# A change to a kernel

A Trainium2 kernel in raw Bass. Each change is traced through the code before it is run; then its result is given, and at the end why.

## The inputs

The reference program's inputs, by name, type and shape:

~~~text
x: float32 [4, 512, 512]
ctx_2048: float32 [4, 512, 512]
g_xattn: float32 [1]
g_ffn: float32 [1]
L0_ffn_gamma: float32 [512]
L0_ffn_beta: float32 [512]
L0_ffn_mu: float32 [512, 16, 128]
L0_ffn_scale: float32 [1]
L0_ffn_W1: float32 [16, 512, 128]
L0_ffn_b1: float32 [16, 128]
L0_ffn_W2: float32 [16, 128, 512]
L0_ffn_b2: float32 [16, 512]
~~~

## The kernel

This version passes the check below. Parts that the changes do not touch are left out, as marked.

~~~python
from contextlib import ExitStack
import concourse.bass as bass
from concourse import mybir
ALU = mybir.AluOpType
ACT = mybir.ActivationFunctionType
AX_X = mybir.AxisListType.X
F32 = mybir.dt.float32
F32R = mybir.dt.float32r
F16 = mybir.dt.float16
BF16 = mybir.dt.bfloat16
I32 = mybir.dt.int32
P = 128
FP8_MAX = 448.0
ACT_EPS, W_EPS = 1e-4, 1e-6
LN_EPS, L2_EPS = 1e-5, 1e-12
EXP_MASK = 0x7F800000
UNIT = 2.0 ** 13
LOGIT_ROOM = 60.0
def flamingo_block(nc, x, ctx_w, g_xattn, g_ffn, gamma, beta, mu, scale, w1, b1, w2, b2, out):
    B, N, D = x.shape
    _, E, S = mu.shape
    H = w1.shape[2]
    KD = D // P
    NT = N // P
    G = 4
    NG = E // G
    W = G * S
    assert S == P and H == P and N == 512 and D == 512 and W == 512 and NG == 4 and NT == 4 and KD == 4
    x_rows = x.rearrange("b n d -> (b n) d")
# ... lines 30 to 35 left out
    with ExitStack() as es:
        def sb(name, shape, dt=F32):
            return es.enter_context(nc.sbuf_tensor(name, shape, dt))
        def sem(name):
            return es.enter_context(nc.semaphore(name))
        acc = [es.enter_context(nc.psum_tensor(f"acc{t}", [P, D], F32)) for t in range(NT)]
        ps_l = es.enter_context(nc.psum_tensor("ps_l", [P, N], F32))
        ps_zh = es.enter_context(nc.psum_tensor("ps_zh", [P, N], F32))
        ps_t = es.enter_context(nc.psum_tensor("ps_t", [P, N], F32))
        ps_y = es.enter_context(nc.psum_tensor("ps_y", [P, N], F32))
# ... lines 46 to 75 left out
        x1 = sb("x1", [P, NT, D])
# ... lines 77 to 95 left out
        with nc.sbuf_tensor("prod", [P, 2, D], F32) as prod:
# ... lines 97 to 100 left out
        with nc.sbuf_tensor("mu_raw", [P, KD, E * S], F32) as mu_raw, nc.sbuf_tensor("w1_raw", [P, KD, E * H], F32) as w1_raw:
# ... lines 102 to 113 left out
        x1_dram = nc.dram_tensor("x1_dram", [B * N, D], F32, kind="Internal").ap()
# ... lines 115 to 118 left out
        x_in = [sem(f"x_in{t}") for t in range(NT)]
        ctx_in = [sem(f"ctx_in{i}") for i in range(2)]
        x1_stored = [sem(f"x1_stored{t}") for t in range(NT)]
# ... lines 122 to 131 left out
        q_done, q_turned, q_copied = sem("q_done"), sem("q_turned"), sem("q_copied")
# ... lines 133 to 151 left out
        EARLY_BANKS = (ps_y, ps_l, ps_zh, ps_t)
        FIRST_Q = 3 * NT
        class Chain:
            def __init__(self, engine, semaphore, start=0):
                self.engine, self.semaphore, self.start, self.count = engine, semaphore, start, 0
            def then(self, instruction):
                self.count += 1
                instruction.then_inc(self.semaphore, 1)
                self.engine.wait_ge(self.semaphore, self.start + self.count)
        def hold(engine):
            engine.sem_inc(held, 1)
        def by_block(ap):
            return ap.rearrange("p (k c) -> p k c", c=P)
        def spread(ap, n=P):
            return ap.rearrange("p (k a) -> p k a", a=1).to_broadcast([P, 4, n])
        def flat(ap):
            return ap.rearrange("p a b -> p (a b)")
        def nth(b, t):
            return b * NT + t
        def nth_product(b, t, kb):
            return b * (NT * KD) + ((t // 2) * 2 * KD + 2 * kb + t % 2)
        def banks16(bank):
            return bank[:, 0:D // 2].bitcast(BF16)
        def u_view(u, par, t):
            return u[:, :].rearrange("p (a k n) -> p a k n", a=2, k=KD)[:, bass.ds(par, 1), :, t * P:(t + 1) * P].rearrange(
                "p a k n -> p (a k) n")
        block = es.enter_context(nc.Block())
        @block.sync
        def _(sp):
            def load_ctx(b, t, n, later):
                if later:
                    sp.wait_ge(q_done, n - 1)
                sp.dma_start(work[:, t % 2, 0, :], ctx_rows[bass.ds((b % B) * N + t * P, P), :]).then_inc(ctx_in[t % 2], 16)
            def load_x(b, t):
                sp.dma_start(x1[:, t, :], x_rows[bass.ds(b * N + t * P, P), :]).then_inc(x_in[t], 16)
            def store_x1(b, t):
                sp.wait_ge(prod_added, nth_product(b, t, KD - 1) + 1)
                sp.dma_start(x1_dram[bass.ds(b * N + t * P, P), :], x1[:, t, :]).then_inc(x1_stored[t], 16)
            def load_b1(n, g):
                if n is not None:
                    sp.wait_ge(hb_done, n)
                sp.dma_start(b1_bc[:, :], b1_flat[bass.ds(g * W, W)].partition_broadcast(P)).then_inc(b1_in, 16)
            def outputs(b):
                for t in range(NT):
                    sp.wait_ge(out_written[t], (b + 1) * 16)
                    sp.wait_ge(x1_stored[t], b * 16 + 16)
                    sp.dma_start(last[:, t, :], x1_dram[bass.ds(b * N + t * P, P), :]).then_inc(last_in[t], 16)
                for t in range(NT):
                    sp.wait_ge(out_ready, nth(b, t) + 1)
                    sp.dma_start(out_rows[bass.ds(b * N + t * P, P), :], last[:, t, :]).then_inc(out_written[t], 16)
            for t in range(NT):
                sp.sem_inc(out_written[t], 16)
# ... lines 204 to 207 left out
            for dst, src in ((gx, g_xattn), (gf, g_ffn), (sc_in, scale), (gam, gamma), (bet, beta)):
                sp.dma_start(dst[:, :], src.partition_broadcast(P)).then_inc(consts_in, 16)
            for k in range(KD):
                sp.dma_start(mu_raw[:, k, :], mu_dram[:, k]).then_inc(mu_in[k], 16)
                sp.dma_start(w1_raw[:, k, :].rearrange("p (c h) -> p c h", h=H), w1_dram[:, k]).then_inc(w1_in[k], 16)
            sp.dma_start(b2_raw, b2).then_inc(b2_in, 16)
            for t in range(2, NT):
                load_ctx(0, t, t, True)
            load_b1(None, 0)
            for t in range(NT):
                store_x1(0, t)
            sp.wait_ge(unit_turned, NT)
            for t in range(NT):
                load_ctx(1, t, 2 * NT + t, True)
            with sp.Fori(0, B - 1) as b:
                for t in range(NT):
                    sp.wait_ge(x1_stored[t], b * 16 + 16)
                    load_x(b + 1, t)
                load_b1(b * NG + 1, 1)
                load_b1(b * NG + 2, 2)
                store_x1(b + 1, 0)
# ... lines 229 to 231 left out
                store_x1(b + 1, 3)
                sp.wait_ge(unit_turned, nth(b + 1, NT - 1) + 1)
                n = b * (2 * NT) + (FIRST_Q + NT)
                load_ctx(b + 2, 0, n, True)
                load_ctx(b + 2, 1, n + 1, True)
                load_b1(b * NG + 4, 0)
                load_ctx(b + 2, 2, n + 2, True)
                load_ctx(b + 2, 3, n + 3, True)
                outputs(b)
# ... lines 241 to 243 left out
            for t in range(NT):
                sp.wait_ge(out_written[t], 16 * B + 16)
        @block.gpsimd
        def _(pool):
            def reduce_weights(b, t):
                w = t % 2
                pool.wait_ge(w_amax_done, nth(b, t) + 1)
                hold(pool)
                nc.gpsimd.partition_all_reduce(amax_all[:, w, :], amax[:, w, :], P, bass.bass_isa.ReduceOp.max).then_inc(w_amax_all, 1)
            def root(b, t, col_in, waits, col_out, exponent, done):
                w = t % 2
                pool.wait_ge(waits, nth(b, t) + 1)
                src = stat[:, w, 7:8] if col_in is None else norm[:, w, col_in:col_in + 1]
                nc.gpsimd.tensor_tensor(norm[:, w, col_out:col_out + 1], src, exponent, ALU.pow).then_inc(done, 1)
            def x_rstd(b, t):
                root(b, t, None, x_var_done, 0, mhalf[:, 0:1], x_rstd_done)
            def rstd1(b, t):
                root(b, t, None, var1_done, 1, mhalf[:, 0:1], rstd1_done)
            def rstd2(b, t):
                root(b, t, None, var2_done, 2, mhalf[:, 0:1], rstd2_done)
            def l2(b, t):
                root(b, t, 3, squares_done, 4, half[:, :], l2_done)
            def round_(n, w, link, first=False):
                a, m = work[:, w, 0, :], work[:, w, 1, :]
                pool.wait_ge(q_step_done, n + 1)
                link.then(nc.gpsimd.tensor_tensor(a, a, m, ALU.add))
                if not first:
                    pool.wait_ge(q_turned, n - 1)
                nc.gpsimd.tensor_tensor(q16[:, w, :], a, m, ALU.subtract).then_inc(q_done, 1)
            def add(b, t, kb):
                pool.wait_ge(prod_scaled, nth_product(b, t, kb) + 1)
                nc.gpsimd.tensor_tensor(x1[:, t, :], x1[:, t, :], prod[:, t % 2, :], ALU.add).then_inc(prod_added, 1)
            def affine(b, t, link):
                y = work[:, t % 2, 0, :]
                pool.wait_ge(ln_done, nth(b, t) + 1)
                link.then(nc.gpsimd.tensor_tensor(y, y, gam[:, :], ALU.mult))
                nc.gpsimd.tensor_tensor(y, y, bet[:, :], ALU.add).then_inc(affine_done, 1)
            def load_w2(b, e):
                hold(pool)
                pool.dma_start(w2_raw[:, :], w2_dram[:, e, :]).then_inc(w2_in, 16)
            def split_w2(b, e):
                i, s = b * E + e, e % 2
                pool.wait_ge(w2_in, i * 16 + 16)
                pool.wait_ge(f_done, i + 1)
                hold(pool)
                nc.gpsimd.tensor_scalar(w2_hi[:, s, :], w2_raw[:, :], 1.0, 1.0, ALU.mult, ALU.mult).then_inc(w2_half, 1)
                pool.wait_ge(w2_half, i + 1)
                nc.gpsimd.tensor_tensor(w2_lo[:, s, :], w2_raw[:, :], w2_hi[:, s, :].bitcast(F32), ALU.subtract).then_inc(w2_split, 1)
                pool.wait_ge(w2_split, i + 1)
                load_w2(b, (e + 1) % E)
# ... lines 294 to 313 left out
            pool.wait_ge(dve_w1, KD + 1)
            nc.gpsimd.partition_all_reduce(w1_unit[:, 1:2], w1_unit[:, 0:1], P, bass.bass_isa.ReduceOp.max).then_inc(w1_all_max, 1)
            pool.wait_ge(mu_clamped, 1)
            nc.gpsimd.tensor_tensor(mu_norm[:, 1, :], mu_norm[:, 0, :], mhalf[:, :], ALU.pow).then_inc(mu_rooted, 1)
# ... lines 318 to 332 left out
            def batch(b, aside):
# ... lines 334 to 337 left out
                        split_w2(b, e)
                    return
                x_rstd(b + 1, 0)
                x_rstd(b + 1, 1)
                split_w2(b, 0)
                split_w2(b, 1)
                x_rstd(b + 1, 2)
                round_(n_x, 0, link)
                round_(n_x + 1, 1, link)
                x_rstd(b + 1, 3)
                split_w2(b, 2)
                split_w2(b, 3)
                add(b + 1, 0, 0)
                round_(n_x + 2, 0, link)
                add(b + 1, 1, 0)
                round_(n_x + 3, 1, link)
                add(b + 1, 0, 1)
                add(b + 1, 1, 1)
                add(b + 1, 0, 2)
                split_w2(b, 4)
                split_w2(b, 5)
                add(b + 1, 1, 2)
                add(b + 1, 0, 3)
                split_w2(b, 6)
                add(b + 1, 1, 3)
                rstd1(b + 1, 0)
                add(b + 1, 2, 0)
                rstd1(b + 1, 1)
                add(b + 1, 3, 0)
                split_w2(b, 7)
                add(b + 1, 2, 1)
                rstd2(b + 1, 0)
                add(b + 1, 3, 1)
                add(b + 1, 2, 2)
                rstd2(b + 1, 1)
                add(b + 1, 3, 2)
                affine(b + 1, 0, link)
                add(b + 1, 2, 3)
                add(b + 1, 3, 3)
                affine(b + 1, 1, link)
                rstd1(b + 1, 2)
                l2(b + 1, 0)
                rstd1(b + 1, 3)
# ... lines 381 to 408 left out
        def _(act):
            def scale_blocks(n, w):
                act.wait_ge(q_scale_done, n + 1)
                a = work[:, w, 0, :]
                for kb in range(KD):
                    cols = slice(kb * P, (kb + 1) * P)
                    ins = nc.scalar.activation(a[:, cols], a[:, cols], ACT.Copy, scale=quant[:, w, kb:kb + 1])
                ins.then_inc(q_scaled, 1)
            def keep_w(n, t, bank):
                act.wait_ge(q_turned, n + 1)
                nc.scalar.activation(wT[:, :, t * P:(t + 1) * P], by_block(banks16(bank)), ACT.Copy).then_inc(q_copied, 1)
            def keep_x(n, t, bank):
                act.wait_ge(q_turned, n + 1)
                nc.scalar.activation(qT[:, t, :, :], by_block(banks16(bank)), ACT.Copy).then_inc(q_copied, 1)
            def squares(b, t):
                act.wait_ge(affine_done, nth(b, t) + 1)
                w = t % 2
                nc.scalar.activation(work[:, w, 1, :], work[:, w, 0, :], ACT.Square, accum_out=norm[:, w, 3:4]).then_inc(squares_done, 1)
            def unit(b, t):
                act.wait_ge(rl2_done, nth(b, t) + 1)
                w = t % 2
                nc.scalar.activation(work[:, w, 0, :], work[:, w, 0, :], ACT.Copy, scale=norm[:, w, 5:6]).then_inc(unit_done, 1)
            def keep_u(b, t, par, bank):
                act.wait_ge(unit_turned, nth(b, t) + 1)
                hold(act)
                nc.scalar.activation(u_view(uT_hi, par, t), by_block(bank[:, :]), ACT.Copy).then_inc(uT_hi_done, 1)
# ... lines 435 to 441 left out
            def split_y(i, j, par):
                act.wait_ge(y_done, i + j + 1)
                hold(act)
                nc.scalar.activation(y_hi[:, j, :], ps_y[:, :], ACT.Copy, scale=y_scale[:, bass.ds(par * NT + j, 1)]).then_inc(y_hi_done, 1)
            def split_e(i, j):
                act.wait_ge(t_done, i + j + 1)
                nc.scalar.activation(e_hi[:, j, :, :], ps_t[:, :].rearrange("p (t s) -> p t s", s=S), ACT.Copy).then_inc(e_hi_done, 1)
            def split_z(i, j):
                act.wait_ge(z_done, i + j + 1)
                nc.scalar.activation(z_hi[:, :], ps_zh[:, :], ACT.Copy).then_inc(z_hi_done, 1)
            def group(b, g, follows, par, aside):
                i = b * E + g * G
                aside(g, "s")
                act.wait_ge(hb_done, b * NG + g + 1)
                nc.scalar.activation(hn[:, :, :], hn[:, :, :], ACT.Gelu).then_inc(gelu_done, 1)
                aside(g, "h")
                for j in range(G):
                    if follows and j == 0:
                        exp(i + G, 0, True)
                        split_y(i + G, 0, par)
                        aside(g, "y-")
                    split_z(i, j)
                    if follows and j + 1 < G:
                        exp(i + G, j + 1, True)
                    aside(g, f"z{j}")
                    if follows and j + 1 < G:
                        split_y(i + G, j + 1, par)
                    aside(g, f"y{j}")
                    if follows:
                        split_e(i + G, j)
                    aside(g, f"e{j}")
            def batch(b, follows):
                n_x, n_w = b * (2 * NT) + FIRST_Q, b * (2 * NT) + (FIRST_Q + NT)
                this, after = b % 2, (b + 1) % 2
                def aside(g, at):
                    if not follows:
                        return
                    at = (g, at)
                    if at == (0, "y0"):
                        scale_blocks(n_x, 0)
                        scale_blocks(n_x + 1, 1)
                    elif at == (0, "y1"):
                        keep_x(n_x, 0, ps_l)
                    elif at == (0, "e1"):
                        keep_x(n_x + 1, 1, ps_y)
                    elif at == (0, "z2"):
                        scale_blocks(n_x + 2, 0)
                        scale_blocks(n_x + 3, 1)
                    elif at == (1, "s"):
                        keep_x(n_x + 2, 2, ps_y)
                    elif at == (1, "h"):
                        keep_x(n_x + 3, 3, ps_t)
                    elif at == (2, "h"):
                        squares(b + 1, 0)
                    elif at == (2, "y-"):
                        squares(b + 1, 1)
                    elif at == (2, "z0"):
                        unit(b + 1, 0)
                        unit(b + 1, 1)
                    elif at == (2, "y0"):
                        keep_u(b + 1, 0, after, ps_l)
                    elif at == (2, "e0"):
                        keep_u(b + 1, 1, after, ps_y)
                    elif at == (2, "y1"):
                        squares(b + 1, 2)
                    elif at == (2, "e1"):
                        squares(b + 1, 3)
                    elif at == (2, "z2"):
                        unit(b + 1, 2)
                        unit(b + 1, 3)
                    elif at == (2, "y2"):
                        keep_u(b + 1, 2, after, ps_l)
                    elif at == (2, "e2"):
                        keep_u(b + 1, 3, after, ps_y)
                    elif at == (3, "z0"):
                        scale_blocks(n_w, 0)
                        scale_blocks(n_w + 1, 1)
                    elif at == (3, "y1"):
                        keep_w(n_w, 0, ps_l)
                        scale_blocks(n_w + 2, 0)
                        scale_blocks(n_w + 3, 1)
                    elif at == (3, "e1"):
                        keep_w(n_w + 1, 1, ps_y)
                    elif at == (3, "y2"):
                        keep_w(n_w + 2, 2, ps_l)
                    elif at == (3, "e2"):
                        keep_w(n_w + 3, 3, ps_y)
                for g in range(NG):
                    group(b, g, follows or g < NG - 1, after if g == NG - 1 else this, aside)
            act.wait_ge(consts_in, 16 * 5)
# ... lines 532 to 570 left out
        def _(dve):
            def statistics(src, w, link, done):
                link.then(nc.vector.bn_stats(stat[:, w, 0:6], src))
                hold(dve)
                link.then(nc.vector.bn_aggr(stat[:, w, 6:8], stat[:, w, 0:6]))
                nc.vector.tensor_scalar(stat[:, w, 7:8], stat[:, w, 7:8], LN_EPS, None, ALU.add).then_inc(done, 1)
            def standardise(dst, src, w, col, waits, n):
                dve.wait_ge(waits, n + 1)
                return nc.vector.tensor_scalar(dst, src, stat[:, w, 6:7], norm[:, w, col:col + 1], ALU.subtract, ALU.mult)
            def w_amax(b, t):
                dve.wait_ge(ctx_in[t % 2], b * 32 + (t // 2) * 16 + 16)
                nc.vector.tensor_reduce(amax[:, t % 2, :], by_block(work[:, t % 2, 0, :]), AX_X, ALU.max,
                                        apply_absolute_value=True).then_inc(w_amax_done, 1)
            def w_scale(b, t, n, link):
                w = t % 2
                dve.wait_ge(w_amax_all, nth(b, t) + 1)
                link.then(nc.vector.tensor_scalar(w_dequant[:, :, t], amax_all[:, w, :], W_EPS, 1.0 / FP8_MAX, ALU.max, ALU.mult))
                nc.vector.reciprocal(quant[:, w, :], w_dequant[:, :, t]).then_inc(q_scale_done, 1)
            def x_stats(b, t, link):
                dve.wait_ge(x_in[t], b * 16 + 16)
                statistics(x1[:, t, :], t % 2, link, x_var_done)
            def x_scale(b, t, n, link, first=False):
                w = t % 2
                a = work[:, w, 0, :]
                dve.wait_ge(q_done, n - 1)
                link.then(standardise(a, x1[:, t, :], w, 0, x_rstd_done, nth(b, t)))
                link.then(nc.vector.tensor_reduce(amax[:, w, :], by_block(a), AX_X, ALU.max, apply_absolute_value=True))
                link.then(nc.vector.tensor_scalar(x_dequant[:, t, :], amax[:, w, :], ACT_EPS, 1.0 / FP8_MAX, ALU.max, ALU.mult))
                link.then(nc.vector.reciprocal(quant[:, w, :], x_dequant[:, t, :]))
                nc.vector.tensor_scalar(x_dequant[:, t, :], x_dequant[:, t, :], tgx[:, :], None, ALU.mult).then_inc(q_scale_done, 1)
            def step(n, w, link):
                a, m = work[:, w, 0, :], work[:, w, 1, :]
                dve.wait_ge(q_scaled, n + 1)
                link.then(nc.vector.tensor_scalar(m.bitcast(I32), a.bitcast(I32), EXP_MASK, None, ALU.bitwise_and))
                nc.vector.tensor_scalar(m, m, 2.0 ** -6, 1.5 * 2.0 ** 20, ALU.max, ALU.mult).then_inc(q_step_done, 1)
            def dequants(t, link):
                link.then(nc.vector.tensor_tensor(dequant[:, t % 2, :, :], spread(x_dequant[:, t, :], NT), w_dequant[:, :, :], ALU.mult))
            def scale_product(b, t, kb, bank, first=False):
                n, w = nth_product(b, t, kb), t % 2
                dve.wait_ge(prod_done, n + 1)
                if not first:
                    dve.wait_ge(prod_added, n - 1)
                nc.vector.tensor_tensor(by_block(prod[:, w, :]), by_block(bank[:, :]), spread(dequant[:, w, kb, :]), ALU.mult).then_inc(prod_scaled, 1)
            def stats1(b, t, link):
                dve.wait_ge(prod_added, nth_product(b, t, KD - 1) + 1)
                statistics(x1[:, t, :], t % 2, link, var1_done)
            def stats2(b, t, link):
                y = work[:, t % 2, 0, :]
                if t >= 2:
                    dve.wait_ge(unit_turned, nth(b, t) - 1)
                link.then(standardise(y, x1[:, t, :], t % 2, 1, rstd1_done, nth(b, t)))
                statistics(y, t % 2, link, var2_done)
            def layernorm(b, t):
                y = work[:, t % 2, 0, :]
                standardise(y, y, t % 2, 2, rstd2_done, nth(b, t)).then_inc(ln_done, 1)
            def rl2(b, t, par, link):
                w = t % 2
                dve.wait_ge(l2_done, nth(b, t) + 1)
                link.then(nc.vector.tensor_scalar(norm[:, w, 4:5], norm[:, w, 4:5], L2_EPS, None, ALU.max))
                link.then(nc.vector.tensor_scalar(y_scale[:, bass.ds(par * NT + t, 1)], norm[:, w, 4:5], w1_unit[:, 4:5], None, ALU.mult))
                link.then(nc.vector.reciprocal(norm[:, w, 5:6], norm[:, w, 4:5]))
                nc.vector.tensor_scalar(norm[:, w, 5:6], norm[:, w, 5:6], UNIT, None, ALU.mult).then_inc(rl2_done, 1)
            def split_u(b, t, par, bank):
                dve.wait_ge(uT_hi_done, nth(b, t) + 1)
                nc.vector.tensor_tensor(u_view(uT_lo, par, t), by_block(bank[:, :]), u_view(uT_hi, par, t), ALU.subtract).then_inc(uT_lo_done, 1)
            def split_y(i, j, par):
                dve.wait_ge(y_hi_done, i + j + 1)
                nc.vector.scalar_tensor_tensor(y_lo[:, j, :], ps_y[:, :], y_scale[:, bass.ds(par * NT + j, 1)], y_hi[:, j, :].bitcast(F32),
                                               ALU.mult, ALU.subtract).then_inc(y_lo_done, 1)
            def split_z(i, j):
                dve.wait_ge(z_hi_done, i + j + 1)
                nc.vector.tensor_tensor(z_lo[:, :], ps_zh[:, :], z_hi[:, :].bitcast(F32), ALU.subtract).then_inc(z_lo_done, 1)
# ... lines 643 to 655 left out
            def group(b, g, follows, par, aside):
                i, n = b * E + g * G, b * NG + g + 1
                aside(g, "s")
                dve.wait_ge(exp_done, i + G)
                nc.vector.reciprocal(rden[:, :], den[:, :]).then_inc(rden_done, 1)
                dve.wait_ge(rden_done, n)
                dve.wait_ge(h_done, n)
                nc.vector.tensor_tensor(hn[:, :, :], by_block(ps_zh[:, :]), spread(rden[:, :]), ALU.mult).then_inc(hn_done, 1)
                dve.wait_ge(hn_done, n)
                dve.wait_ge(b1_in, n * 16)
                nc.vector.tensor_tensor(hn[:, :, :], hn[:, :, :], by_block(b1_bc[:, :]), ALU.add).then_inc(hb_done, 1)
                dve.wait_ge(gelu_done, n)
                nc.vector.tensor_copy(h_hi[:, :, :], hn[:, :, :]).then_inc(h_hi_done, 1)
                dve.wait_ge(h_hi_done, n)
                nc.vector.tensor_tensor(h_lo[:, :, :], hn[:, :, :], h_hi[:, :, :].bitcast(F32), ALU.subtract).then_inc(h_lo_done, 1)
                aside(g, "h")
                if follows:
                    split_y(i + G, 0, par)
                for j in range(G):
                    split_z(i, j)
                    if follows and j + 1 < G:
                        split_eT(i + G, j, True)
                    aside(g, f"z{j}")
                    if follows and j + 1 < G:
                        split_y(i + G, j + 1, par)
                    aside(g, f"y{j}")
                    if follows:
                        split_e(i + G, (g + 1) % NG * G, j, par)
                        if j + 1 == G:
                            split_eT(i + G, j, True)
                    aside(g, f"e{j}")
            def batch(b, follows):
# ... lines 688 to 690 left out
                def aside(g, at):
                    at = (g, at)
                    if at == (NG - 1, "z1"):
                        dve.wait_ge(mass_turned, b + 1)
                        nc.vector.tensor_copy(massT_hi[:, :], ps_t[0:E, :]).then_inc(mass_split, 1)
                        dve.wait_ge(mass_split, b * 2 + 1)
                        nc.vector.tensor_tensor(massT_lo[:, :], ps_t[0:E, :], massT_hi[:, :].bitcast(F32), ALU.subtract).then_inc(mass_split, 1)
                    if not follows:
                        return
                    if at == (0, "s"):
                        x_stats(b + 1, 0, link)
                        x_stats(b + 1, 1, link)
                    elif at == (0, "z0"):
                        x_scale(b + 1, 0, n_x, link)
                        x_scale(b + 1, 1, n_x + 1, link)
                    elif at == (0, "e0"):
                        step(n_x, 0, link)
                        step(n_x + 1, 1, link)
                    elif at == (0, "z1"):
                        x_stats(b + 1, 2, link)
                        x_stats(b + 1, 3, link)
                    elif at == (0, "e1"):
                        x_scale(b + 1, 2, n_x + 2, link)
                        x_scale(b + 1, 3, n_x + 3, link)
                    elif at == (0, "z2"):
                        dequants(0, link)
                        dequants(1, link)
                        scale_product(b + 1, 0, 0, ps_t)
                    elif at == (0, "y2"):
                        step(n_x + 2, 0, link)
                        step(n_x + 3, 1, link)
                        scale_product(b + 1, 1, 0, ps_l)
                    elif at == (0, "e2"):
                        scale_product(b + 1, 0, 1, ps_y)
                    elif at == (0, "e3"):
                        scale_product(b + 1, 1, 1, ps_y)
                        scale_product(b + 1, 0, 2, ps_l)
                    elif at == (1, "z0"):
                        scale_product(b + 1, 1, 2, ps_t)
                    elif at == (1, "y0"):
                        scale_product(b + 1, 0, 3, ps_l)
                    elif at == (1, "e0"):
                        scale_product(b + 1, 1, 3, ps_y)
                        stats1(b + 1, 0, link)
                        dequants(2, link)
                        dequants(3, link)
                    elif at == (1, "z1"):
                        scale_product(b + 1, 2, 0, ps_t)
                        stats1(b + 1, 1, link)
                    elif at == (1, "y1"):
                        scale_product(b + 1, 3, 0, ps_l)
                    elif at == (1, "e1"):
                        scale_product(b + 1, 2, 1, ps_y)
                        stats2(b + 1, 0, link)
                    elif at == (1, "z2"):
                        scale_product(b + 1, 3, 1, ps_t)
                    elif at == (1, "y2"):
                        scale_product(b + 1, 2, 2, ps_l)
                        stats2(b + 1, 1, link)
                    elif at == (1, "e2"):
                        scale_product(b + 1, 3, 2, ps_y)
                    elif at == (1, "e3"):
                        layernorm(b + 1, 0)
                        scale_product(b + 1, 2, 3, ps_y)
                        scale_product(b + 1, 3, 3, ps_l)
                    elif at == (2, "s"):
                        layernorm(b + 1, 1)
                        stats1(b + 1, 2, link)
                    elif at == (2, "h"):
                        stats1(b + 1, 3, link)
                    elif at == (2, "z0"):
                        rl2(b + 1, 0, after, link)
# ... lines 763 to 799 left out
                for g in range(NG):
                    if g == NG - 1:
                        dve.wait_ge(e_sum_done, b * E + E)
                        nc.vector.tensor_copy(mass_sum[:, :, :], mass[:, bass.ds(this * NT, NT), :]).then_inc(mass_sum_done, 1)
                        nc.vector.tensor_reduce(z_row[:, :], mass[:, bass.ds(this * NT, NT), :], AX_X, ALU.add).then_inc(zr_done, 1)
                        dve.wait_ge(zr_done, b * 3 + 1)
# ... lines 806 to 897 left out
        def _(pe):
# ... lines 899 to 906 left out
            def turn_q(n, w, bank):
                pe.wait_ge(q_done, n + 1)
                for kb in range(KD):
                    ins = nc.tensor.transpose(banks16(bank)[:, kb * P:(kb + 1) * P], q16[:, w, kb * P:(kb + 1) * P], ident16[:, :])
                ins.then_inc(q_turned, 1)
            def product(b, t, kb, bank, n_q):
                pe.wait_ge(q_copied, n_q)
                nc.tensor.matmul(bank[:, :], qT[:, t, kb, :], wT[:, kb, :], start=True, stop=True).then_inc(prod_done, 1)
# ... lines 915 to 920 left out
            def u_base(par):
                pe.reg_mov(u_reg, par * (KD * N))
                return pe.snap(u_reg, min_val=0, max_val=KD * N)
            def logits(i, j, g, par):
                cols = bass.ds(g * W + j * S, S)
                base = u_base(par)
                three(ps_l[:, :], [(mu_hi[:, k, cols], mu_lo[:, k, cols], uT_hi[:, bass.ds(base + k * N, N)],
                                    uT_lo[:, bass.ds(base + k * N, N)]) for k in range(KD)]).then_inc(l_done, 1)
            def project(i, j, g, par):
                cols = bass.ds(g * W, W)
                base = u_base(par)
                three(ps_y[:, :], [(uT_hi[:, bass.ds(base + (k * N + j * P), P)], uT_lo[:, bass.ds(base + (k * N + j * P), P)],
                                    w1_hi[:, k, cols], w1_lo[:, k, cols]) for k in range(KD)]).then_inc(y_done, 1)
            def turn(i, j):
                pe.wait_ge(exp_done, i + j + 1)
                for t in range(NT):
                    ins = nc.tensor.transpose(ps_t[:, t * P:(t + 1) * P], eT[:, j, t * P:(t + 1) * P], ident[:, :])
                ins.then_inc(t_done, 1)
# ... lines 939 to 945 left out
            def combine(i, j, n):
                if j == 0:
                    pe.wait_ge(h_lo_done, n)
                else:
                    pe.wait_ge(z_lo_done, i + j)
                pe.wait_ge(eT_lo_done, i + j + 1)
                three(ps_zh[:, :], [(h_hi[:, j, :], h_lo[:, j, :], eT_hi[:, j, :], eT_lo[:, j, :])]).then_inc(z_done, 1)
            def expand(i, j, first=False):
                pe.wait_ge(z_lo_done, i + j + 1)
                pe.wait_ge(w2_split, i + j + 1)
                for t in range(NT):
                    rows = slice(t * P, (t + 1) * P)
                    ins = three(acc[t][:, :], [(z_hi[:, rows], z_lo[:, rows], w2_hi[:, j % 2, :], w2_lo[:, j % 2, :])], start=first,
                                stop=False, check=False)
                ins.then_inc(f_done, 1)
            def batch(b, follows):
                n_x, n_w = b * (2 * NT) + FIRST_Q, b * (2 * NT) + (FIRST_Q + NT)
                this, after = b % 2, (b + 1) % 2
                plan = {
                    (0, "c1"): ("x", 0), (0, "b1"): ("x", 1), (0, "a2"): ("p", 0, 0), (0, "c2"): ("p", 1, 0), (0, "b2"): ("p", 0, 1),
                    (0, "b3"): ("p", 1, 1), (0, "c3"): ("p", 0, 2),
                    (1, "bs"): ("x", 2), (1, "as"): ("x", 3), (1, "a0"): ("p", 1, 2), (1, "c0"): ("p", 0, 3), (1, "b0"): ("p", 1, 3),
                    (1, "a1"): ("p", 2, 0), (1, "c1"): ("p", 3, 0), (1, "b1"): ("p", 2, 1), (1, "a2"): ("p", 3, 1), (1, "c2"): ("p", 2, 2),
                    (1, "b2"): ("p", 3, 2), (1, "b3"): ("p", 2, 3), (1, "c3"): ("p", 3, 3),
                    (2, "c0"): ("u", 0), (2, "b0"): ("u", 1), (2, "c2"): ("u", 2), (2, "b2"): ("u", 3),
                    (3, "c1"): ("w", 0), (3, "b1"): ("w", 1), (3, "c2"): ("w", 2), (3, "b2"): ("w", 3),
                } if follows else {}
                plan[(3, "a1")] = ("m",)
                bank_of = {"a": ps_t, "b": ps_y, "c": ps_l}
                def read(g, place):
                    what = plan.get((g % NG, place))
                    if what is None:
                        return
                    kind = what[0]
                    if kind == "x":
                        pe.wait_ge(q_copied, n_x + what[1] + 1)
                    elif kind == "w":
                        pe.wait_ge(q_copied, n_w + what[1] + 1)
                    elif kind == "p":
                        pe.wait_ge(prod_scaled, nth_product(b + 1, what[1], what[2]) + 1)
                    elif kind == "u":
                        pe.wait_ge(uT_lo_done, nth(b + 1, what[1]) + 1)
                    else:
                        pe.wait_ge(mass_split, b * 2 + 2)
                def aside(g, place, i):
                    what = plan.get((g, place))
                    if what is None:
                        return
                    kind, bank = what[0], bank_of[place[0]]
                    j = 0 if place[1] == "s" else int(place[1])
                    if place[0] == "a":
                        pe.wait_ge(e_sum_done, i + j if follows else i)
                    elif place[0] == "c":
                        pe.wait_ge(exp_done, i + min(j + 2, G))
                    elif place != "bs":
                        pe.wait_ge(y_lo_done, i + min(j + 2, G))
                    if place == "bs":
                        read(g - 1, "b3")
                    if place == "a0":
                        read(g, "as")
                    if place == "b3":
                        read(g, "b2")
                    if place == "c3":
                        read(g, "c2")
                    if kind == "x":
                        turn_q(n_x + what[1], what[1] % 2, bank)
                    elif kind == "w":
                        turn_q(n_w + what[1], what[1] % 2, bank)
                    elif kind == "p":
                        product(b + 1, what[1], what[2], bank, n_x + (what[1] + 1 if g == 0 else NT))
                    elif kind == "u":
                        turn_u(b + 1, what[1], bank)
                    else:
                        pe.wait_ge(mass_sum_done, b + 1)
                        for t in range(NT):
                            ins = nc.tensor.transpose(ps_t[0:E, t * P:(t + 1) * P], mass_sum[:, t, :], ident[:, :])
                        ins.then_inc(mass_turned, 1)
                for g in range(NG):
# ... lines 1024 to 1029 left out
                    if more:
                        if g > 0:
                            read(g - 1, "c3")
                        if g == NG - 1:
                            pe.wait_ge(uT_lo_done, b * NT + 2 * NT)
                        pe.wait_ge(exp_done, i + G)
                        logits(i + G, 0, nxt, par)
                        if g > 0:
                            read(g - 1, "b3")
                        read(g, "bs")
                        pe.wait_ge(y_lo_done, i + G)
                        project(i + G, 0, nxt, par)
                    for j in range(G):
                        combine(i, j, n)
                        if more and j + 1 < G:
                            pe.wait_ge(exp_done, i + G + j + 1)
                            if j >= 1:
                                read(g, f"c{j - 1}")
                            logits(i + G, j + 1, nxt, par)
                        if j + 1 < G:
                            aside(g, f"a{j}", i + G)
                        if more and j + 1 < G:
                            pe.wait_ge(y_lo_done, i + G + j + 1)
                            if j >= 1:
                                read(g, f"b{j - 1}")
                            project(i + G, j + 1, nxt, par)
                        if j + 1 < G:
                            aside(g, f"c{j}", i + G)
                        if j + 1 < G:
                            expand(i, j, first=(g == 0 and j == 0))
                        aside(g, f"b{j}", i + G)
                        if more:
                            if j >= 1:
                                pe.wait_ge(e_sum_done, i + G + j)
# ... lines 1064 to 1067 left out
                            turn(i + G, j)
                        if j + 1 == G:
                            aside(g, f"c{j}", i + G)
                            expand(i, j)
                pe.wait_ge(mass_split, b * 2 + 2)
                for t in range(NT):
                    rows = slice(t * P, (t + 1) * P)
# ... lines 1075 to 1077 left out
            for n in range(2 * NT):
                if n >= 2:
                    pe.wait_ge(q_copied, n - 1)
                turn_q(n, n % 2, (ps_t, ps_y)[n % 2])
            pe.wait_ge(ones_done, 1)
# ... lines 1083 to 1093 left out
            for t in range(0, NT, 2):
                for kb in range(KD):
                    for i in (t, t + 1):
# ... lines 1097 to 1099 left out
                        else:
                            pe.wait_ge(q_copied, 2 * NT)
                        if t and kb < 2:
                            pe.wait_ge(uT_lo_done, t)
# ... lines 1104 to 1131 left out
_INS = ["x", "ctx_2048", "g_xattn", "g_ffn", "L0_ffn_gamma", "L0_ffn_beta", "L0_ffn_mu", "L0_ffn_scale",
        "L0_ffn_W1", "L0_ffn_b1", "L0_ffn_W2", "L0_ffn_b2"]
def kernel(**inputs):
# ... lines 1135 to 1140 left out
    for name in _INS:
        a = _np.ascontiguousarray(inputs[name])
        arrays[f"in_{name}_dram"] = a
        args.append(nc.dram_tensor(f"in_{name}_dram", a.shape, _mybir.dt.from_np(a.dtype), kind="ExternalInput").ap())
    args.append(nc.dram_tensor("out_dram", arrays["in_x_dram"].shape, _mybir.dt.float32, kind="ExternalOutput").ap())
# ... lines 1146 to 1149 left out
~~~

## The check

Each version is built for the chip and then run in the instruction-level simulator with its race detector on. The run must end, and the outputs must be finite and agree with the reference within bounds. A version can fail by a data race, a semaphore race, a deadlock, NaN or inf, wrong values, a read of memory that it has not written, or a refusal by the build. The simulator fills memory that was never written with NaN and refuses most reads of bytes that still belong to an earlier tile.

## Change 1, to the kernel above

~~~diff
--- before.py
+++ after.py
@@ -183,7 +183,7 @@
                     sp.wait_ge(q_done, n - 1)
                 sp.dma_start(work[:, t % 2, 0, :], ctx_rows[bass.ds((b % B) * N + t * P, P), :]).then_inc(ctx_in[t % 2], 16)
             def load_x(b, t):
-                sp.dma_start(x1[:, t, :], x_rows[bass.ds(b * N + t * P, P), :]).then_inc(x_in[t], 16)
+                sp.dma_start(x1[:, t, :], x_rows[bass.ds((b % B) * N + t * P, P), :]).then_inc(x_in[t], 16)
             def store_x1(b, t):
                 sp.wait_ge(prod_added, nth_product(b, t, KD - 1) + 1)
                 sp.dma_start(x1_dram[bass.ds(b * N + t * P, P), :], x1[:, t, :]).then_inc(x1_stored[t], 16)
@@ -194,6 +194,7 @@
             def outputs(b):
                 for t in range(NT):
                     sp.wait_ge(out_written[t], (b + 1) * 16)
+                    hold(sp)
                     sp.wait_ge(x1_stored[t], b * 16 + 16)
                     sp.dma_start(last[:, t, :], x1_dram[bass.ds(b * N + t * P, P), :]).then_inc(last_in[t], 16)
                 for t in range(NT):
@@ -219,10 +220,9 @@
             sp.wait_ge(unit_turned, NT)
             for t in range(NT):
                 load_ctx(1, t, 2 * NT + t, True)
+                sp.wait_ge(x1_stored[t], 16)
+                load_x(1, t)
             with sp.Fori(0, B - 1) as b:
-                for t in range(NT):
-                    sp.wait_ge(x1_stored[t], b * 16 + 16)
-                    load_x(b + 1, t)
                 load_b1(b * NG + 1, 1)
                 load_b1(b * NG + 2, 2)
                 store_x1(b + 1, 0)
@@ -234,6 +234,9 @@
                 n = b * (2 * NT) + (FIRST_Q + NT)
                 load_ctx(b + 2, 0, n, True)
                 load_ctx(b + 2, 1, n + 1, True)
+                for t in range(NT):
+                    sp.wait_ge(x1_stored[t], b * 16 + 32)
+                    load_x(b + 2, t)
                 load_b1(b * NG + 4, 0)
                 load_ctx(b + 2, 2, n + 2, True)
                 load_ctx(b + 2, 3, n + 3, True)
@@ -338,14 +341,14 @@
                         split_w2(b, e)
                     return
                 x_rstd(b + 1, 0)
+                split_w2(b, 0)
                 x_rstd(b + 1, 1)
-                split_w2(b, 0)
                 split_w2(b, 1)
-                x_rstd(b + 1, 2)
                 round_(n_x, 0, link)
                 round_(n_x + 1, 1, link)
+                split_w2(b, 2)
+                x_rstd(b + 1, 2)
                 x_rstd(b + 1, 3)
-                split_w2(b, 2)
                 split_w2(b, 3)
                 add(b + 1, 0, 0)
                 round_(n_x + 2, 0, link)
@@ -353,28 +356,28 @@
                 round_(n_x + 3, 1, link)
                 add(b + 1, 0, 1)
                 add(b + 1, 1, 1)
-                add(b + 1, 0, 2)
                 split_w2(b, 4)
                 split_w2(b, 5)
+                add(b + 1, 0, 2)
                 add(b + 1, 1, 2)
+                split_w2(b, 6)
                 add(b + 1, 0, 3)
-                split_w2(b, 6)
                 add(b + 1, 1, 3)
                 rstd1(b + 1, 0)
                 add(b + 1, 2, 0)
                 rstd1(b + 1, 1)
+                split_w2(b, 7)
                 add(b + 1, 3, 0)
-                split_w2(b, 7)
+                rstd2(b + 1, 0)
                 add(b + 1, 2, 1)
-                rstd2(b + 1, 0)
                 add(b + 1, 3, 1)
+                rstd2(b + 1, 1)
                 add(b + 1, 2, 2)
-                rstd2(b + 1, 1)
+                affine(b + 1, 0, link)
                 add(b + 1, 3, 2)
-                affine(b + 1, 0, link)
                 add(b + 1, 2, 3)
+                affine(b + 1, 1, link)
                 add(b + 1, 3, 3)
-                affine(b + 1, 1, link)
                 rstd1(b + 1, 2)
                 l2(b + 1, 0)
                 rstd1(b + 1, 3)
@@ -477,15 +480,16 @@
                     if not follows:
                         return
                     at = (g, at)
-                    if at == (0, "y0"):
+                    if at == (0, "z0"):
                         scale_blocks(n_x, 0)
+                    elif at == (0, "y0"):
                         scale_blocks(n_x + 1, 1)
                     elif at == (0, "y1"):
                         keep_x(n_x, 0, ps_l)
                     elif at == (0, "e1"):
                         keep_x(n_x + 1, 1, ps_y)
+                        scale_blocks(n_x + 2, 0)
                     elif at == (0, "z2"):
-                        scale_blocks(n_x + 2, 0)
                         scale_blocks(n_x + 3, 1)
                     elif at == (1, "s"):
                         keep_x(n_x + 2, 2, ps_y)
@@ -522,10 +526,10 @@
                         scale_blocks(n_w + 3, 1)
                     elif at == (3, "e1"):
                         keep_w(n_w + 1, 1, ps_y)
-                    elif at == (3, "y2"):
-                        keep_w(n_w + 2, 2, ps_l)
                     elif at == (3, "e2"):
-                        keep_w(n_w + 3, 3, ps_y)
+                        keep_w(n_w + 2, 2, ps_y)
+                    elif at == (3, "e3"):
+                        keep_w(n_w + 3, 3, ps_l)
                 for g in range(NG):
                     group(b, g, follows or g < NG - 1, after if g == NG - 1 else this, aside)
             act.wait_ge(consts_in, 16 * 5)
@@ -699,64 +703,67 @@
                         return
                     if at == (0, "s"):
                         x_stats(b + 1, 0, link)
+                    elif at == (0, "h"):
                         x_stats(b + 1, 1, link)
+                        x_scale(b + 1, 0, n_x, link)
                     elif at == (0, "z0"):
-                        x_scale(b + 1, 0, n_x, link)
                         x_scale(b + 1, 1, n_x + 1, link)
+                    elif at == (0, "y0"):
+                        step(n_x, 0, link)
                     elif at == (0, "e0"):
-                        step(n_x, 0, link)
                         step(n_x + 1, 1, link)
                     elif at == (0, "z1"):
                         x_stats(b + 1, 2, link)
                         x_stats(b + 1, 3, link)
+                    elif at == (0, "y1"):
+                        x_scale(b + 1, 2, n_x + 2, link)
                     elif at == (0, "e1"):
-                        x_scale(b + 1, 2, n_x + 2, link)
                         x_scale(b + 1, 3, n_x + 3, link)
                     elif at == (0, "z2"):
                         dequants(0, link)
                         dequants(1, link)
                         scale_product(b + 1, 0, 0, ps_t)
+                        step(n_x + 2, 0, link)
                     elif at == (0, "y2"):
-                        step(n_x + 2, 0, link)
+                        scale_product(b + 1, 1, 0, ps_l)
                         step(n_x + 3, 1, link)
-                        scale_product(b + 1, 1, 0, ps_l)
                     elif at == (0, "e2"):
                         scale_product(b + 1, 0, 1, ps_y)
                     elif at == (0, "e3"):
-                        scale_product(b + 1, 1, 1, ps_y)
-                        scale_product(b + 1, 0, 2, ps_l)
+                        scale_product(b + 1, 1, 1, ps_l)
                     elif at == (1, "z0"):
-                        scale_product(b + 1, 1, 2, ps_t)
+                        scale_product(b + 1, 0, 2, ps_t)
                     elif at == (1, "y0"):
-                        scale_product(b + 1, 0, 3, ps_l)
+                        scale_product(b + 1, 1, 2, ps_l)
                     elif at == (1, "e0"):
-                        scale_product(b + 1, 1, 3, ps_y)
+                        scale_product(b + 1, 0, 3, ps_y)
+                    elif at == (1, "z1"):
+                        scale_product(b + 1, 1, 3, ps_t)
                         stats1(b + 1, 0, link)
                         dequants(2, link)
                         dequants(3, link)
-                    elif at == (1, "z1"):
-                        scale_product(b + 1, 2, 0, ps_t)
+                    elif at == (1, "y1"):
+                        scale_product(b + 1, 2, 0, ps_l)
                         stats1(b + 1, 1, link)
-                    elif at == (1, "y1"):
-                        scale_product(b + 1, 3, 0, ps_l)
                     elif at == (1, "e1"):
-                        scale_product(b + 1, 2, 1, ps_y)
+                        scale_product(b + 1, 3, 0, ps_y)
+                    elif at == (1, "z2"):
+                        scale_product(b + 1, 2, 1, ps_t)
                         stats2(b + 1, 0, link)
-                    elif at == (1, "z2"):
-                        scale_product(b + 1, 3, 1, ps_t)
                     elif at == (1, "y2"):
-                        scale_product(b + 1, 2, 2, ps_l)
+                        scale_product(b + 1, 3, 1, ps_l)
+                    elif at == (1, "e2"):
+                        scale_product(b + 1, 2, 2, ps_y)
                         stats2(b + 1, 1, link)
-                    elif at == (1, "e2"):
-                        scale_product(b + 1, 3, 2, ps_y)
                     elif at == (1, "e3"):
                         layernorm(b + 1, 0)
+                        scale_product(b + 1, 3, 2, ps_l)
+                        layernorm(b + 1, 1)
+                    elif at == (2, "s"):
                         scale_product(b + 1, 2, 3, ps_y)
-                        scale_product(b + 1, 3, 3, ps_l)
-                    elif at == (2, "s"):
-                        layernorm(b + 1, 1)
+                        scale_product(b + 1, 3, 3, ps_t)
+                    elif at == (2, "h"):
                         stats1(b + 1, 2, link)
-                    elif at == (2, "h"):
                         stats1(b + 1, 3, link)
                     elif at == (2, "z0"):
                         rl2(b + 1, 0, after, link)
@@ -963,12 +970,13 @@
                 this, after = b % 2, (b + 1) % 2
                 plan = {
                     (0, "c1"): ("x", 0), (0, "b1"): ("x", 1), (0, "a2"): ("p", 0, 0), (0, "c2"): ("p", 1, 0), (0, "b2"): ("p", 0, 1),
-                    (0, "b3"): ("p", 1, 1), (0, "c3"): ("p", 0, 2),
-                    (1, "bs"): ("x", 2), (1, "as"): ("x", 3), (1, "a0"): ("p", 1, 2), (1, "c0"): ("p", 0, 3), (1, "b0"): ("p", 1, 3),
-                    (1, "a1"): ("p", 2, 0), (1, "c1"): ("p", 3, 0), (1, "b1"): ("p", 2, 1), (1, "a2"): ("p", 3, 1), (1, "c2"): ("p", 2, 2),
-                    (1, "b2"): ("p", 3, 2), (1, "b3"): ("p", 2, 3), (1, "c3"): ("p", 3, 3),
+                    (0, "c3"): ("p", 1, 1),
+                    (1, "bs"): ("x", 2), (1, "as"): ("x", 3), (1, "a0"): ("p", 0, 2), (1, "c0"): ("p", 1, 2), (1, "b0"): ("p", 0, 3),
+                    (1, "a1"): ("p", 1, 3), (1, "c1"): ("p", 2, 0), (1, "b1"): ("p", 3, 0), (1, "a2"): ("p", 2, 1), (1, "c2"): ("p", 3, 1),
+                    (1, "b2"): ("p", 2, 2), (1, "c3"): ("p", 3, 2),
+                    (2, "bs"): ("p", 2, 3), (2, "as"): ("p", 3, 3),
                     (2, "c0"): ("u", 0), (2, "b0"): ("u", 1), (2, "c2"): ("u", 2), (2, "b2"): ("u", 3),
-                    (3, "c1"): ("w", 0), (3, "b1"): ("w", 1), (3, "c2"): ("w", 2), (3, "b2"): ("w", 3),
+                    (3, "c1"): ("w", 0), (3, "b1"): ("w", 1), (3, "b2"): ("w", 2), (3, "c3"): ("w", 3),
                 } if follows else {}
                 plan[(3, "a1")] = ("m",)
                 bank_of = {"a": ps_t, "b": ps_y, "c": ps_l}
@@ -1000,11 +1008,9 @@
                     elif place != "bs":
                         pe.wait_ge(y_lo_done, i + min(j + 2, G))
                     if place == "bs":
-                        read(g - 1, "b3")
+                        read(g - 1, "b2")
                     if place == "a0":
                         read(g, "as")
-                    if place == "b3":
-                        read(g, "b2")
                     if place == "c3":
                         read(g, "c2")
                     if kind == "x":
@@ -1035,29 +1041,25 @@
                         pe.wait_ge(exp_done, i + G)
                         logits(i + G, 0, nxt, par)
                         if g > 0:
-                            read(g - 1, "b3")
+                            read(g - 1, "b2")
                         read(g, "bs")
                         pe.wait_ge(y_lo_done, i + G)
                         project(i + G, 0, nxt, par)
                     for j in range(G):
                         combine(i, j, n)
+                        if j + 1 < G:
+                            aside(g, f"a{j}", i + G)
                         if more and j + 1 < G:
                             pe.wait_ge(exp_done, i + G + j + 1)
                             if j >= 1:
                                 read(g, f"c{j - 1}")
                             logits(i + G, j + 1, nxt, par)
-                        if j + 1 < G:
-                            aside(g, f"a{j}", i + G)
-                        if more and j + 1 < G:
                             pe.wait_ge(y_lo_done, i + G + j + 1)
                             if j >= 1:
                                 read(g, f"b{j - 1}")
                             project(i + G, j + 1, nxt, par)
                         if j + 1 < G:
                             aside(g, f"c{j}", i + G)
-                        if j + 1 < G:
-                            expand(i, j, first=(g == 0 and j == 0))
-                        aside(g, f"b{j}", i + G)
                         if more:
                             if j >= 1:
                                 pe.wait_ge(e_sum_done, i + G + j)
@@ -1068,7 +1070,9 @@
                             turn(i + G, j)
                         if j + 1 == G:
                             aside(g, f"c{j}", i + G)
-                            expand(i, j)
+                        expand(i, j, first=(g == 0 and j == 0))
+                        if j + 1 < G:
+                            aside(g, f"b{j}", i + G)
                 pe.wait_ge(mass_split, b * 2 + 2)
                 for t in range(NT):
                     rows = slice(t * P, (t + 1) * P)
~~~

### Trace

**Step 1. The diff, hunk by hunk.**
- `load_x`: source row wraps with `b % B`; touches `x1`, `x_in`.
- `outputs`: adds `hold(sp)`, an increment of `held`.
- SP: `load_x(1, t)` moves before the loop; `load_x(b + 2, t)` moves into it after `x1_stored[t]` reaches `b*16+32`.
- Pool: `split_w2`, `x_rstd`, `add`, `rstd`, `affine` reordered.
- ACT: `scale_blocks` moved earlier; `keep_w(n_w+2)` now reads ps_y at (3,e2), and `keep_w(n_w+3)` reads ps_l at (3,e3).
- DVE: statistics, scales, steps and products moved between asides and banks.
- PE plan: the b3 places vanish; (2,bs) and (2,as) are new; w2 sits on b2 (ps_y) and w3 on c3 (ps_l).
- PE `aside` and `read`: b2 replaces b3.
- PE loop: aside a before `logits`, `turn` before `expand`, aside b last.

**Step 2. Does the early `load_x` overwrite live data?** In trip b, SP has passed `unit_turned >= nth(b+1,3)+1`, so `stats2` of all four tiles of batch b+1 is over. The wait `x1_stored[t] >= b*16+32` is that batch's full store: batch 0 gives 16, batch 1 gives 32. At b=0, x1 takes batch 2. At b=B-2 the index is B, wrapped to 0, so the address is in range; the extra 16 on `x_in` meets no printed waiter. Before the loop, `unit_turned >= 4` and `x1_stored[t] >= 16` guard the same bytes. One DMA per `x_in[t]` is in flight. That closes it.

**Step 3. `hold(sp)`.** It increments `held`, which several engines already increment, and no printed line waits on it. No data moves.

**Step 4. Group 0: is there a cycle?** `x_scale(0)` at (0,h) needs `x_rstd` 0, Pool's first item. `split_w2(b,0)` next needs only `f_done`; its initial offset is in omitted lines, but the request is the same as before. `x_rstd` 1 follows `x_stats` 1 at h. ACT z0 scales n_x and DVE y0 steps it; ACT y0 scales n_x+1 and DVE e0 steps it. Pool rounds both, and PE c1 and b1 turn them. `split_w2(b,2)` wants the first `expand`, which precedes c1. `x_rstd` 2 then frees `x_scale(2)` at y1, ACT e1 scales it, and DVE z2 steps it. No loop here.

**Step 5. The product numbers.** With base 0, `scale_product` n waits `prod_added >= n-1`.
- (0,e2), n=2, needs 1: `add(0,0)` follows `split_w2(b,3)`, which wants the second `expand`.
- (1,e0), n=6, needs 5: `add(0,2)` after splits 4 and 5, which want experts 2 and 3.
- (1,z1), n=7, needs 6. `stats1(0)` there needs 7, behind split 6 and so `expand` of expert 4, issued in j=0.
- (1,y2), n=11, needs 10, behind split 7 and expert 5, issued in j=1.
- (1,e2), n=12, needs 11, behind `rstd2(0)`, whose variance comes at z2.
- (2,s), n=14 and 15, need 13 and 14, behind `rstd2(1)` and `affine(0)`; both feeders precede them on DVE.

The prior items are always earlier in the chain, so no deadlock appears.

**Step 6. Do banks match between plan and readers?** (1,a0) is p(0,2) in ps_t and DVE reads ps_t at z0; (1,a1) is p(1,3), read at z1; c3 of group 1 is p(3,2) in ps_l, read at e3; bs and as of group 2 are p(2,3) in ps_y and p(3,3) in ps_t, read at (2,s). All agree.

**Step 7. Who protects (2,as)?** `read(g, "as")` sits inside `aside` for a0, and group 2 has no a0, so it never runs. The next writer is `turn(i+G, 0)`. Before it, `combine` waits `h_lo_done >= n`, incremented by DVE after its (2,s) products; VectorE is strict FIFO. The bank is free by then.

**Step 8. ps_y at group edges.** (1,bs) and (2,bs) call `read(g-1,"b2")`, and `project(…,0)` calls `read(g,"bs")`. For w2 in group 3, ACT copies ps_y at e2, before `split_z(i,3)`. PE's final `expand(i,3)` waits `z_lo_done >= i+4`, which DVE raises after `z_hi_done` from that split. ScalarE's FIFO therefore covers the w2 copy before the next batch's `project`.

**Step 9. ps_l at the batch edge: does the same chain cover w3?** PE issues `turn_q(n_w+3, 1, ps_l)` at (3,c3), then `expand(i,3)`. ACT runs `keep_w(n_w + 3, 3, ps_l)` at (3,e3), behind `split_z(i,3)` and behind `split_e(i+G,3)`. So neither `z_lo_done` nor an `e`-split semaphore implies that copy.

The next writer of ps_l is `logits(i + G, 0, nxt, par)` in group 0 of the next batch. Its printed guards are `if g > 0: read(g - 1, "c3")`, skipped at g=0, and `pe.wait_ge(exp_done, i + G)`. The last of those exps ran on ACT in group 3 at j=2, before e3. The batch tail waits `mass_split`, raised by DVE at z1.

With b=0: n_w=16, the copy raises `q_copied` to 20, yet the first printed PE wait that includes it is the (0,a2) product's `q_copied >= n_x+1 = 21`, well after four `logits` writes into ps_l.

**Step 10. Was it covered before?** Formerly w2 was copied from ps_l at y2 and w3 from ps_y at e2, both ahead of `split_z(i,3)`, so `expand(i,3)` closed them. The move to e3 leaves that cover.

**Step 11. Could an omitted line close it?** Part of each group's opening, `slots` and the loop wrapper are omitted. The printed producers available there (e, y, z splits) all precede e3 on ACT. Only an unseen explicit wait on `q_copied` would order it, and the former placement needed none. In `read`, `"w"` uses this batch's n_w, so a wrapped read at g=0 would ask for a future count.

**Step 12. Weighing.** The reordering itself shows no cycle, and the x prefetch is guarded. The one open access is `logits` writing ps_l against ACT's `keep_w(n_w+3)` read. The PSUM skill page describes a TensorE write meeting a ScalarE read in one bank and quadrant as a collision; timing may usually keep them apart, but no printed wait orders them. The forecast is a data race on ps_l at the first batch boundary, with doubt left for the omitted lines.

Verdict before the run: it fails with a data race (chance of passing: 24 in 100).

### Result

The version failed with a data race.

~~~text
PsumBankConflict: PSUM bank conflict (core 0): PE WRITE(ps_l) and the earlier Activation READ(ps_l) both use PSUM bank 4, partitions 0-31, and nothing orders them: the earlier instruction is Activation instruction #218 and engine PE is only synchronized with Activation instructions through #217.
Prior Instruction I-1747 : ACT Activation wait:S[q_turned]>=R[Activation_tmp_1710] out=[dt.bfloat16@wT_set+384:[[2048, 128], [512, 4], [1, 128]]] in=[dt.bfloat16@ps_l_set:[[1024, 128], [1, 512]], 0, 1, 0] func=ActivationFunctionType.Copy  update:S[q_copied]++1
Current Instruction I-4365 :  PE Matmult out=[dt.float32@ps_l_set:[[512, 128], [1, 512]]] in=[dt.float16@uT_hi_set:R[PE_tmp_4363][[4096, 128], [1, 512]], dt.float16@mu_hi_set+512:[[8192, 128], [1, 128]]] start_tensor_calc=True stop_tensor_calc=False tile_size=(128, 128) tile_position=(0, 0) 
~~~

## Trying a fix

Step 9 found this fault. Activation #218 is `keep_w(n_w + 3, 3, ps_l)` (`wT` offset 384, t=3); the Matmult with `mu_hi` offset 512 is group 0's first `logits`. At batch b it needs `q_copied >= n_x`: b=1 gives 20.

~~~diff
--- before.py
+++ after.py
@@ -1037,4 +1037,6 @@
                         if g > 0:
                             read(g - 1, "c3")
+                        else:
+                            pe.wait_ge(q_copied, n_x)
                         if g == NG - 1:
                             pe.wait_ge(uT_lo_done, b * NT + 2 * NT)
~~~

The previous batch's last `keep_w` raises `q_copied` to n_x, so the wait covers both moved copies, also in the last batch. At b=0 it asks for 12, likely reached by copies before the loop. The next increment follows a later `turn_q`, hence the wait, so no cycle or semaphore race is expected. A hidden fault in the reordered banks or left-out lines remains the main risk. Chance of passing: 77 in 100.

The patched version passed the check.

The pass confirms that this one wait orders ps_l at the batch edge; the patched version was not run on a chip. It cures the fault and keeps every moved line of the change. The overlap it rules out between the next batch's first `logits` and the previous batch's last `keep_w` is the fault itself. That the count 12 at b=0 is reached before the loop rested on left-out lines, and the run bears it out.

## Why change 1 failed

The deciding rule comes from the message and the PSUM page of the Trainium skill: accesses by two engines to one bank and quadrant must be ordered. Before the change both late copies ran ahead of `split_z(i, 3)`, so the `z_lo_done` wait in `expand(i, 3)` covered them. That page says an overlap of a TensorE write and a ScalarE read raises `PSUM_COLLISION` and mostly gives the reader wrong data, so on a chip `wT` could receive wrong values.

The trace in hindsight. Step 9 decided it, and step 10 rightly named the lost `expand(i, 3)` cover.

One count in step 9 is false: "well after four `logits` writes into ps_l". `aside` a2 runs before `logits(i + G, 3, ...)`, so three precede the wait for 21. Nor is that wait the first printed one that covers the copy, and only the first write is exposed: `combine` at j=0 waits `h_lo_done`, which follows `gelu_done` and so the e3 copy on ACT.

Step 11's "Only an unseen explicit wait on `q_copied` would order it" is too narrow: a wait on the new group's `h_lo_done` before `logits` would order it too, since that group's Gelu follows the e3 copy on ACT. Steps 11 and 12 left a doubt about omitted lines. The message settles it: nothing unseen ordered the pair. Steps 2 to 8 named no second fault, and the patched version showed none. Step 4's "needs only `f_done`" is false, since `split_w2` also waits `w2_in`, but that wait makes no cycle.

To carry over. When the last reader of a PSUM bank in a loop body moves later on its engine, find the bank's first writer in the next trip. Check that a wait at or before it covers that reader's own increment, or one that can only come after the reader has finished, especially where a guard such as `if g > 0` skips the first group.
